# A change to a kernel

A Trainium2 kernel in raw Bass. Each change is traced through the code before it is run; then its result is given, and at the end why.

## The inputs

The reference program's inputs, by name, type and shape:

~~~text
L0_attn_x: float32 [4, 512, 256]
L0_attn_Wq: float32 [256, 2048]
L0_attn_Wkv: float32 [256, 1024]
L0_attn_Wo: float32 [2048, 256]
L0_ffn_SU_ug: float32 [256]
L0_ffn_SU_dp: float32 [1024]
L0_ffn_Wscale_ug: float32 [2048]
L0_ffn_Wscale_dp: float32 [256]
L0_ffn_W_up: float32 [1024, 256]
L0_ffn_W_gate: float32 [1024, 256]
L0_ffn_W_down: float32 [256, 1024]
L1_attn_w_attn: float32 [256, 768]
L1_attn_w_proj: float32 [256, 256]
L1_ffn_w_gate: float32 [256, 8]
L1_ffn_w_gate_up: float32 [8, 256, 256]
L1_ffn_w_down: float32 [8, 128, 256]
L1_ffn_w_sh_gate_up: float32 [256, 1024]
L1_ffn_w_sh_down: float32 [512, 256]
~~~

## The kernel

This version passes the check below. Parts that the changes do not touch are left out, as marked.

~~~python
from contextlib import ExitStack
import numpy as np
import concourse.bass as bass
from concourse import mybir
ALU = mybir.AluOpType
ACT = mybir.ActivationFunctionType
F32 = mybir.dt.float32
BF16 = mybir.dt.bfloat16
F32R = mybir.dt.float32r
U32 = mybir.dt.uint32
AX = mybir.AxisListType.X
P = 128
B, T, D = 4, 512, 256
TT = T // P
KC = D // P
HQ, HK, DH = 32, 8, 64
G0 = HK
H1, D1 = 16, 16
HEADS = 4
G1 = H1 // HEADS
INTER = 1024
MT = INTER // P
E, TOPK, I_MOE, I_SH = 8, 2, 128, 512
SH = I_SH // P
# ... lines 25 to 29 left out
PROB_AT = [0, 128, 384, 768]
# ... lines 31 to 38 left out
        self.name, self.groups, self.dh, self.rope, self.shared_kv = name, groups, dh, rope, shared_kv
        self.rows = 64 if dh == 64 else 32
# ... lines 41 to 45 left out
        self.turned = self.q_tiles + 1
# ... lines 47 to 49 left out
FIRST = Attention("a0", G0, DH, True, True)
SECOND = Attention("a1", G1, D1, False, False)
def build(nc, x, Wq, Wkv, Wo, SU_ug, SU_dp, Ws_ug, Ws_dp, W_up, W_gate, W_down, w_attn, w_proj,
          w_router, w_gate_up, w_down, w_sh_gate_up, w_sh_down, c_ident, c_had, c_rope, c_mask, c_experts, c_rest, out):
    with ExitStack() as ctx:
        def sem(name):
            return ctx.enter_context(nc.semaphore(name))
        def sb(name, shape, dt=F32, at=ctx):
            return at.enter_context(nc.sbuf_tensor(name, shape, dt))
# ... lines 59 to 68 left out
        early_in, early_zeroed = sem("early_in"), sem("early_zeroed")
# ... lines 70 to 82 left out
        def norm_rows(dve, b, sums, sums_done, stats_done, var_ready, rstd_ready, normed):
# ... lines 84 to 94 left out
            for r in range(TT):
                at = x_all[:, b * TT + r, :]
# ... lines 97 to 101 left out
        def fetch_x(sp, stage, normed, fetch_more=None):
            sp.wait_ge(x_in, 16)
            with sp.Fori(0, B - 1) as b:
                if fetch_more:
                    fetch_more(sp, b)
                sp.wait_ge(x_turned, (stage * B + b) * KC + KC)
# ... lines 108 to 110 left out
            sp.wait_ge(x_turned, (stage * B + B) * KC)
            sp.wait_ge(normed, TT)
            sp.dma_start(x_cur[:], x_all[:, 0:TT, :]).then_inc(x_loaded, 16)
            sp.wait_ge(x_loaded, 16 * (B + 1) + stage * B * 16)
# ... lines 115 to 123 left out
        with ExitStack() as st:
            mask32 = sb("mask32", [P, P], F32, st)
            const_in = sem("const_in")
            with nc.Block() as block:
                @block.sync
                def _(sp):
                    sp.dma_start(ident[:], c_ident).then_inc(const_in, 16)
                    sp.dma_start(rest_rows[:], c_rest).then_inc(const_in, 16)
                    sp.dma_start(mask32[:], c_mask).then_inc(const_in, 16)
                    sp.dma_start(x_cur[:], x.rearrange("b (t p) d -> b p t d", p=P)[0]).then_inc(x_loaded, 16)
                @block.vector
                def _(dve):
                    dve.memset(half[:], -0.5)
# ... lines 137 to 143 stand in the diff
                def asem(name):
                    return sem(f"{a.name}_{name}")
                GR, NPV = a.groups, a.pv_groups
                NT = 3 * HEADS
                QK = HEADS + a.kv_heads
                out_tiles = GR * NPV
                width = max(a.cols, NARROW)
                w_qkv = [tmp(f"w_qkv{n}", [P, KC, GR, width], F32R) for n in range(2)]
                w_out = tmp("w_out", [P, out_tiles, D]) if out_weights is None else out_weights
                if a.rope:
                    rope = tmp("rope", [P, 2, TT, DH])
# ... lines 155 to 166 left out
                rowsum = tmp("rowsum", [P, 2, TT])
                rinv = tmp("rinv", [P, 2, TT])
                o_t = tmp("o_t", [P, out_tiles, T])
                if raw is None:
# ... lines 171 to 178 stand in the diff
                scored, maxed, exped, inverted, normalised = (
                    asem(n) for n in ("scored", "maxed", "exped", "inverted", "normalised"))
                turned, probs_t_ready, pv_done, o_ready = (
                    asem(n) for n in ("turned", "probs_t_ready", "pv_done", "o_ready"))
                out_done, sums, stats_done, var_ready, rstd_ready, normed = (
                    asem(n) for n in ("out_done", "sums", "stats_done", "var_ready", "rstd_ready", "normed"))
# ... lines 185 to 196 left out
                block = st.enter_context(nc.Block())
                def over_groups(eng, group):
                    with eng.Fori(0, B) as b:
                        group(b, 0, b * GR, True, False)
                        with eng.Fori(1, GR - 1) as g:
                            group(b, g, b * GR + g, False, False)
                        group(b, GR - 1, b * GR + (GR - 1), False, True)
# ... lines 204 to 210 stand in the diff
                @block.tensor
                def _(pe):
                    def project(i, t, g):
                        pe.wait_ge(qk_read, i * TT + t + C_PROJ)
# ... lines 215 to 222 left out
                    def turn_qk(i, after=None):
                        if a.rope:
                            pe.wait_ge(qk_ready, i * TT + TT + C_QK)
                        else:
                            pe.wait_ge(qk_read, i * TT + TT + C_PROJ)
                        for n in range(a.turned):
                            at = 0 if n else HEADS
                            at += (n - 1) * a.per_tile if n else 0
                            if after is not None:
                                pe.wait_ge(probs_t_ready, after * NT + 3 * 2 + n + 1 + C_PT)
                            for t in range(TT):
                                src = qk[:, t, at:at + a.per_tile, :].rearrange("p h r -> p (h r)")
                                mm = pe.transpose(t_bank[n][:, t * P:(t + 1) * P], src, ident[:])
                            mm.then_inc(qk_turned, 1)
                    def score(i, h):
                        pe.wait_ge(qk_t_ready, i * a.stacks + (2 + h if a.shared_kv else 2))
                        at = 0 if a.q_stacks > 1 else h * a.rows
                        rows = P if a.q_stacks > 1 else a.rows
                        for c, tiles in enumerate(SCORE_BANKS):
                            pe.wait_ge(exped, i * NT + 3 * (h - 1) + c + 1 + C_EXP)
                            for t, col in tiles:
                                n = (t + 1) * P
                                wide = max(n, NARROW)
                                for m in range(2):
                                    pe.matmul(s_bank[c][:, col:col + wide],
                                              q_t[at:at + rows, h if a.q_stacks > 1 else 0, t * P:(t + 1) * P],
                                              k_t[m][at:at + rows, 0:wide], start=(m == 0), stop=False)
                                mm = pe.matmul(s_bank[c][:, col + n - P:col + n], ident16[:], mask16[:],
                                               start=False, stop=True)
                            mm.then_inc(scored, 1)
                    def turn(i, h, after_qk=None):
                        pe.wait_ge(normalised, i * HEADS + h + 1)
                        for c, tiles in enumerate(TURN_BANKS):
# ... lines 256 to 263 left out
                            mm.then_inc(turned, 1)
                    def pv(i, n):
                        pe.wait_ge(probs_t_ready, i * NT + 3 * (n + 1) * a.per_tile + C_PT)
                        pe.wait_ge(v_ready, i + 1 + C_V)
                        pe.wait_ge(o_ready, i * NPV + n + C_O)
                        for kt in range(TT):
                            for h in range(n * a.per_tile, (n + 1) * a.per_tile):
                                at = (h % a.per_tile) * a.rows
# ... lines 272 to 276 left out
                    def group(b, g, i, first, last):
# ... lines 278 to 292 left out
                        if last:
                            pe.wait_ge(x_t_ready, (stage * B + b + 2) * KC)
# ... lines 295 to 303 left out
                        else:
                            project(i + 1, 1, ng)
                            score(i, 2)
                            project(i + 1, 2, ng)
# ... lines 308 to 316 stand in the diff
                        score(i + 1, 0)
                        if last:
                            turn(i, 3, i + 1)
                            score(i + 1, 1)
                            pv(i, NPV - 1)
                            pe.wait_ge(o_ready, i * NPV + NPV + C_O)
                            pe.wait_ge(qk_read, (i + 2) * TT + C_PROJ)
                            pe.wait_ge(v_read, (i + 2) * TT + C_PROJ)
                            pe.wait_ge(out_loaded, 16 * (stage == 0) + 1)
# ... lines 326 to 332 left out
                    pe.sem_inc(turned, C_TURN)
                    pe.sem_inc(pv_done, C_PV)
                    pe.sem_inc(out_done, C_OUT)
                    pe.sem_inc(out_loaded, 1)
# ... lines 337 to 339 left out
                    pe.wait_ge(w_split, 1)
# ... lines 341 to 343 left out
                    pe.wait_ge(w_split, GR)
# ... lines 345 to 348 left out
                def _(act):
# ... lines 350 to 355 left out
                    def round_qk(i, n):
                        act.wait_ge(qk_turned, i * a.turned + n + 1 + C_TURNQK)
# ... lines 358 to 362 left out
                        else:
                            act.activation(signed[:], t_bank[n][:], ACT.Copy, scale=rest_rows[:, 1:2]).then_inc(
                                qk_rounded, 1)
                    def exp(i, h, banks=range(3)):
                        act.wait_ge(turned, i * NT + 3 * (h - 2) + 3 + C_TURN)
                        for c, tiles in [(c, SCORE_BANKS[c]) for c in banks]:
                            act.wait_ge(maxed, i * NT + 3 * h + c + 1)
                            for t, col in tiles:
                                w, s = (t + 1) * P, STAT_AT[t]
                                e = act.activation(probs[:, h % 2, PROB_AT[t]:PROB_AT[t] + w], s_bank[c][:, col:col + w],
                                                   ACT.Exp, bias=nmax[:, h % 2, s:s + 1],
                                                   accum_out=rowsum[:, h % 2, s:s + 1])
                            e.then_inc(exped, 1)
                    def take_turned(i, h):
                        if h % a.per_tile == 0:
                            act.wait_ge(pv_done, (i - 1) * NPV + h // a.per_tile + 1 + C_PV)
                        for c, w in enumerate(TURN_WIDTH):
                            act.wait_ge(turned, i * NT + 3 * h + c + 1 + C_TURN)
                            act.copy(probs_t[:, h, 512 * c:512 * c + w], t_bank[c][:, 0:w]).then_inc(probs_t_ready, 1)
                    def take_pv(b, g, i, n):
                        act.wait_ge(pv_done, i * NPV + n + 1 + C_PV)
                        act.wait_ge(out_done, b * 2 + C_OUT)
                        act.copy(o_t[:, g * NPV + n, :], pv_bank[:]).then_inc(o_ready, 1)
                    def group(b, g, i, first, last):
# ... lines 387 to 402 left out
                        else:
                            read_v(i + 1, 0)
                            take_turned(i, 0)
                            read_v(i + 1, 1)
                            exp(i, 2)
                            read_v(i + 1, 2)
# ... lines 409 to 418 stand in the diff
                        if last:
                            exp(i + 1, 0)
                            take_turned(i, 3)
                            exp(i + 1, 1)
                            take_pv(b, g, i, NPV - 1)
# ... lines 424 to 426 left out
                    act.sem_inc(probs_t_ready, C_PT)
                    def round_weights(g):
                        act.activation(w_qkv[0][:, :, g, 0:HEADS * a.dh], w_raw[:, :, g, 0:HEADS * a.dh], ACT.Copy, scale=scale)
# ... lines 430 to 443 stand in the diff
                    exp(0, 1)
                    over_groups(act, group)
                @block.vector
                def _(dve):
                    def take_qk(i, t):
                        dve.wait_ge(projected, i * TT + t + 1)
                        src = misc[:, 0:a.qk_cols].rearrange("p (h d) -> p h d", h=QK)
                        if not a.rope:
                            if t == 0:
                                dve.wait_ge(qk_turned, i * a.turned + C_TURNQK)
                            dve.tensor_copy(qk[:, t, :, 0:a.dh], src)
                            dve.tensor_copy(qk[:, t, :, a.dh:], src).then_inc(qk_read, 1)
# ... lines 456 to 465 left out
                        dve.tensor_tensor(by_sin[:, :, hd:DH], src[:, :, 0:hd], sin_hi, ALU.mult).then_inc(qk_read, 1)
                    def maxima(i, h):
                        for c, tiles in enumerate(SCORE_BANKS):
                            dve.wait_ge(scored, i * NT + 3 * h + c + 1)
                            for t, col in tiles:
                                s = STAT_AT[t]
                                m = dve.tensor_reduce(nmax[:, h % 2, s:s + 1], s_bank[c][:, col:col + (t + 1) * P], AX,
                                                      ALU.max, negate=True)
                            m.then_inc(maxed, 1)
                    def normalise(i, h):
# ... lines 476 to 478 left out
                        for t in reversed(range(TT)):
                            s = STAT_AT[t]
                            at = probs[:, h % 2, PROB_AT[t]:PROB_AT[t] + (t + 1) * P]
# ... lines 482 to 498 left out
                    def group(b, g, i, first, last):
# ... lines 500 to 506 left out
                        if last:
                            rest_x(dve, stage * B + b + 1, t_bank)
                            take_qk(i + 1, 0)
                        if not first:
                            normalise(i, 1)
                            take_qk(i + 1, 1)
                        maxima(i, 2)
                        if first:
                            take_qk(i + 1, 1)
# ... lines 516 to 524 stand in the diff
                            if NPV == 2:
                                rest_qk(i + 1, 2)
                            maxima(i + 1, 1)
                            normalise(i + 1, 0)
                            normalise(i + 1, 1)
                            for n, src in enumerate((misc, pv_bank)):
# ... lines 531 to 537 left out
                    if a.rows != a.dh:
                        dve.memset(v_next[:, :, :, a.dh:], 0.0).then_inc(padded, 1)
                    else:
                        dve.sem_inc(padded, 1)
                    def rest_weights(g):
                        q = slice(0, HEADS * a.dh)
                        dve.wait_ge(w_rounded, g + 1)
                        dve.scalar_tensor_tensor(w_qkv[1][:, :, g, q], w_raw[:, :, g, q], scale,
                                                 w_qkv[0][:, :, g, q].bitcast(F32), ALU.mult, ALU.subtract)
                        dve.tensor_tensor(w_qkv[1][:, :, g, HEADS * a.dh:], w_raw[:, :, g, HEADS * a.dh:],
# ... lines 548 to 554 stand in the diff
                    for g in range(1, GR):
                        rest_weights(g)
                    for n in range(a.turned):
                        rest_qk(0, n)
                    dve.wait_ge(x_in, 16)
                    maxima(0, 0)
                    maxima(0, 1)
# ... lines 562 to 565 left out
                def _(pool):
                    def add_rotated(i, t):
                        pool.wait_ge(qk_read, i * TT + t + 1 + C_PROJ)
                        if t == 0:
                            pool.wait_ge(qk_turned, i * a.turned + C_TURNQK)
# ... lines 571 to 574 left out
                    def place_v(i):
                        pool.wait_ge(v_read, i * TT + TT + C_PROJ)
                        pool.wait_ge(pv_done, i * NPV + C_PV)
                        pool.sem_inc(passed, 1)
                        pool.tensor_copy(v[:], v_next[:]).then_inc(v_ready, 1)
                    def group(b, g, i, first, last):
# ... lines 581 to 584 left out
                        if split_more and (first or last):
                            split_more(pool, b, last)
# ... lines 587 to 589 left out
                    if split_more:
                        pool.sem_inc(w2_split, 1)
                    pool.sem_inc(v_ready, C_V)
                    if a.rope:
# ... lines 594 to 614 stand in the diff
        def prepare_first(f_up, f_gate, f_down):
            with ExitStack() as st:
                def tmp(name, shape, dt=F32):
                    return sb(name, shape, dt, st)
# ... lines 619 to 645 stand in the diff
                        for r in range(KC):
                            dve.tensor_scalar(wd_rows[:, r, :], wd_rows[:, r, :], ws_dp[:, r:r + 1], None,
                                              ALU.mult).then_inc(prep_scaled, 1)
                        dve.tensor_scalar(su_ug[:], su_ug[:], D ** -0.5, None, ALU.mult).then_inc(prep_dve, 1)
                        dve.tensor_scalar(su_dp[:], su_dp[:], 0.5 * INTER ** -0.5, None, ALU.mult).then_inc(prep_dve, 1)
                        dve.wait_ge(prep_out, 12)
                        src, dst, n = wd_t, wd_t2, 0
                        h = 1
                        while h < MT:
# ... lines 655 to 660 left out
                            src, dst, h, n = dst, src, 2 * h, n + 1
                        dve.wait_ge(prep_dve, 2)
                        for i in range(2):
                            for kc in range(KC):
                                for c in range(INTER // 512):
# ... lines 666 to 668 left out
                                    at = slice(c * 512, (c + 1) * 512)
# ... lines 670 to 680 left out
                    def _(act):
                        for n in range(8):
                            i, kc, c = n // 4, (n // 2) % 2, n % 2
                            act.wait_ge(prep_turned, n + 1)
                            act.copy(w_t[:, kc, i * INTER + c * 512:i * INTER + (c + 1) * 512],
                                     bank[n % 4][:]).then_inc(prep_out, 1)
                        for n in range(4):
                            act.wait_ge(prep_turned, 8 + n + 1)
                            act.copy(wd_t[:, 2 * n:2 * n + 2, :].rearrange("p c d -> p (c d)"), bank[n % 4][:]).then_inc(prep_out, 1)
                        act.wait_ge(prep_dve, 2)
                        for i in range(2):
                            for kc in range(KC):
                                for c in range(INTER // 512):
                                    n = (i * KC + kc) * 2 + c
                                    act.wait_ge(prep_had, n + 1)
                                    act.activation((f_up, f_gate)[i][0][:, kc, c * 512:(c + 1) * 512], bank[4 + n % 2][:],
                                                   ACT.Copy, scale=su_ug[:, kc:kc + 1]).then_inc(prep_rounded, 1)
                        for c in range(MT):
                            act.wait_ge(prep_had, 8 + c // 2 + 1)
                            act.activation(f_down[0][:, c, :], bank[4 + (c // 2) % 2][:, (c % 2) * D:(c % 2) * D + D],
                                           ACT.Copy, scale=su_dp[:, c:c + 1]).then_inc(prep_rounded, 1)
                    @block.tensor
                    def _(pe):
                        for n in range(8):
                            i, kc, c = n // 4, (n // 2) % 2, n % 2
                            pe.wait_ge(prep_scaled, i * MT + c * 4 + 4)
                            if n >= 4:
                                pe.wait_ge(prep_out, n - 3)
# ... lines 709 to 711 left out
                            mm.then_inc(prep_turned, 1)
                        pe.wait_ge(prep_scaled, 2 * MT + KC)
                        for n in range(4):
                            pe.wait_ge(prep_out, 8 + n - 3)
# ... lines 716 to 718 left out
                            mm.then_inc(prep_turned, 1)
                        pe.wait_ge(prep_out, 8)
# ... lines 721 to 737 left out
        def feed_forward(name, stage, units, experts, unit_weights, down, store, w_router=None, zero_early=None, fetch_early=None):
            with ExitStack() as st:
                def tmp(n, shape, dt=F32):
                    return sb(f"{name}_{n}", shape, dt, st)
                def fsem(n):
                    return sem(f"{name}_{n}")
                steps = experts + 1
# ... lines 745 to 751 stand in the diff
                top_at = tmp("top_at", [P, TT, 8], U32)
                top_atf = tmp("top_atf", [P, TT, 8])
                gap = tmp("gap", [P, TT])
# ... lines 755 to 762 left out
                                      "rounded", "hidden_ready"))
                out_done, sums, stats_done, var_ready, rstd_ready, normed, stored = (
                    fsem(n) for n in ("out_done", "sums", "stats_done", "var_ready", "rstd_ready",
# ... lines 766 to 771 stand in the diff
                C_LOGITS = 1
                ROUTER_OWN = 4 * TT + 5
                block = st.enter_context(nc.Block())
                @block.sync
                def _(sp):
                    if fetch_early:
                        fetch_early(sp)
                    fetch_x(sp, stage, normed)
                    if store:
                        with sp.Fori(0, B) as b:
                            sp.wait_ge(normed, b * TT + TT)
                            sp.dma_start(out[bass.ds(b, 1), :, :].rearrange("b (t p) d -> p (b t) d", p=P),
                                         x_all[:, bass.ts(b, TT), :]).then_inc(stored, 16)
                        sp.wait_ge(stored, 16 * B)
                @block.tensor
# ... lines 787 to 793 stand in the diff
                                    mm = pe.matmul(x_bank[0][:, t * E:(t + 1) * E], x_t[s][:, kc, t * P:(t + 1) * P],
                                                   w_router[m][:, kc, :], start=(s, m, kc) == terms[0],
                                                   stop=(s, m, kc) == terms[-1])
                            mm.then_inc(routed, 1)
                        def hide(u):
                            pe.wait_ge(product_ready, b * units + u - 2 + 1 + C_UNIT)
                            for dst, which, done in ((gate_bank, 0, gate_done), (up_bank, 1, up_done)):
                                terms = [(s, m, kc) for s, m in PARTS for kc in range(KC)]
                                for s, m, kc in terms:
                                    mm = pe.matmul(dst[u % 2][:], unit_weights(s, u, kc, which), x_t[m][:, kc, :],
                                                   start=(s, m, kc) == terms[0], stop=(s, m, kc) == terms[-1])
                                mm.then_inc(done, 1)
                        def descend(step):
                            parts = [step] if step < experts else list(range(experts, units))
                            pe.wait_ge(hidden_ready, b * units + parts[-1] + 1 + C_HID)
                            for n in range(2):
                                pe.wait_ge(sums, b * TT * steps + (step - 1) * TT + 2 * n + 2 + C_SUM)
                                for t in (2 * n, 2 * n + 1):
                                    terms = [(s, m, u) for u in parts for s, m in PARTS]
                                    for s, m, u in terms:
                                        mm = pe.matmul(out_bank[n][:, (t % 2) * D:(t % 2) * D + D],
# ... lines 815 to 825 stand in the diff
                        descend(steps - 1)
                @block.scalar
                def _(act):
                    with act.Fori(0, B) as b:
                        def round_hidden(u):
                            act.wait_ge(product_ready, b * units + u + 1 + C_UNIT)
                            act.copy(hidden[0][:, u % RING, :], product[:, u % 2, :]).then_inc(rounded, 1)
                        for u in range(units):
                            act.wait_ge(gate_done, b * units + u + 1)
                            act.wait_ge(product_ready, b * units + u - 2 + 1 + C_UNIT)
# ... lines 836 to 842 stand in the diff
                        round_x(act, stage * B + b + 1, x_bank)
                @block.vector
                def _(dve):
# ... lines 846 to 848 left out
                    with dve.Fori(0, B) as b:
                        def route():
# ... lines 851 to 884 left out
                        def gate(u):
                            dve.wait_ge(tanh_done, b * units + u + 1)
                            dve.scalar_tensor_tensor(gated[:, u % 2, :], tanh[:, u % 2, :], 1.0, gate_bank[u % 2][:],
                                                     ALU.add, ALU.mult).then_inc(gated_done, 1)
                            dve.wait_ge(gated_done, b * units + u + 1)
                            dve.wait_ge(up_done, b * units + u + 1)
                            dve.wait_ge(hidden_ready, b * units + u - 2 + 1 + C_HID)
                            dve.tensor_tensor(product[:, u % 2, :], gated[:, u % 2, :], up_bank[u % 2][:],
                                              ALU.mult).then_inc(product_ready, 1)
                        def gather(step):
                            for n in range(2):
                                dve.wait_ge(out_done, b * 2 * steps + 2 * step + n + 1)
                                if step:
                                    dve.wait_ge(sums, b * TT * steps + (step - 1) * TT + 2 * n + 2 + C_SUM)
                                for t in (2 * n, 2 * n + 1):
                                    so_far = x_all[:, b * TT + t, :]
                                    src = out_bank[n][:, (t % 2) * D:(t % 2) * D + D]
                                    if experts and step == experts:
                                        s = dve.scalar_tensor_tensor(so_far, src, 0.5, so_far, ALU.mult, ALU.add)
                                    elif step < experts:
                                        s = dve.scalar_tensor_tensor(so_far, src, combine[:, t, step:step + 1], so_far,
                                                                     ALU.mult, ALU.add)
# ... lines 907 to 919 stand in the diff
                @block.gpsimd
                def _(pool):
                    if zero_early:
                        zero_early(pool)
                    pool.sem_inc(hidden_ready, C_HID)
                    with pool.Fori(0, B) as b:
                        for u in range(units):
                            pool.wait_ge(rounded, b * units + u + 1)
# ... lines 928 to 934 stand in the diff
        def zero_second(pool):
            pool.memset(raw_second, 0.0).then_inc(early_zeroed, 1)
            pool.memset(out_second, 0.0).then_inc(early_zeroed, 1)
        def load_second(sp):
            sp.wait_ge(early_zeroed, 2)
            w_raw = raw_second.rearrange("p (k g c) -> p k g c", k=KC, g=G1)
            for kc in range(KC):
                for s in range(3):
                    sp.dma_start(w_raw[:, kc, :, s * n1:(s + 1) * n1],
                                 w_attn[kc * P:(kc + 1) * P, s * D:(s + 1) * D].rearrange("p (g c) -> p g c", c=n1)
                                 ).then_inc(early_in, 16)
            for j in range(HEADS):
                sp.dma_start(out_second[32 * j:32 * j + D1, :, :],
                             w_proj.rearrange("(g j d) n -> j d g n", j=HEADS, d=D1)[j]).then_inc(early_in, 16)
# ... lines 949 to 966 left out
        w2_loaded, w2_rounded, w2_split, router_loaded = (sem(n) for n in ("w2_loaded", "w2_rounded", "w2_split", "router_loaded"))
        def fetch_experts(sp, b):
# ... lines 969 to 977 left out
            for (lo, hi), src in zip(KINDS, sources):
                sp.dma_start(w2_raw[:, lo // B:hi // B, :], src).then_inc(w2_loaded, 16)
        def split_experts(pool, b, last):
# ... lines 981 to 983 left out
            for lo, hi in kinds:
                at = bass.ds(b * ((hi - lo) // B) + lo, (hi - lo) // B)
                pool.sem_inc(passed, 1)
                pool.tensor_copy(w2[0][:, at, :], w2_raw[:, lo // B:hi // B, :])
            pool.tensor_copy(w_router2[0][:], w_router_raw[:]).then_inc(w2_rounded, 1)
            pool.wait_ge(w2_rounded, b * 2 + last + 1)
            for lo, hi in kinds:
                at = bass.ds(b * ((hi - lo) // B) + lo, (hi - lo) // B)
# ... lines 992 to 998 stand in the diff
            at = which * I_SH + (u - E) * P
            return w2[n][:, AT_SHARED + at // D * KC + kc, at % D:at % D + P]
        feed_forward("f1", 3, E + SH, E, expert_weights, lambda n, u: w2[n][:, AT_DOWN + u, :], True, w_router2)
# ... lines 1002 to 1004 left out
def constants():
    had = np.ones((1, 1), np.float32)
    while had.shape[0] < P:
        had = np.block([[had, had], [had, -had]])
# ... lines 1009 to 1011 left out
    rope = np.stack([np.concatenate([cos, cos], 1), np.concatenate([-sin, sin], 1)]).astype(np.float32)
# ... lines 1013 to 1034 left out
~~~

## The check

Each version is built for the chip and then run in the instruction-level simulator with its race detector on. The run must end, and the outputs must be finite and agree with the reference within bounds. A version can fail by a data race, a semaphore race, a deadlock, NaN or inf, wrong values, a read of memory that it has not written, or a refusal by the build. The simulator fills memory that was never written with NaN and refuses most reads of bytes that still belong to an earlier tile. The race detector takes semaphore waits and drains, with what follows from them, as order. Queue order serves between TensorE's matmuls and transposes, except in the row-tile case below; on another engine it does not order a compute instruction's write after an earlier compute instruction's read, whatever the distance. It also counts as data races, when nothing orders them, two engines on one PSUM bank and 32-partition quadrant, reads included; two matmuls from different row tiles of one tiling mode into one bank and quadrant; and two Pool instructions in which different Q7 cores both read or both write the same 16 partitions, the cores being counted from each operand's start partition. A wait on an engine's compute instruction covers its earlier compute instructions. Most reads of SBUF or PSUM bytes last written under another tensor's name are refused, padding included.

## Change 1, to the kernel above

~~~diff
--- before.py
+++ after.py
@@ -137,7 +137,7 @@
                     dve.wait_ge(const_in, 16 * 3)
                     dve.tensor_copy(ident16[:], ident[:])
                     dve.tensor_copy(mask16[:], mask32[:])
-        def attention(a, stage, load_weights, loads, raw, out_weights, scale, fetch_more=None, split_more=None):
+        def attention(a, stage, load_weights, first_loads, loads, raw, out_weights, scale, fetch_more=None, split_more=None):
             with ExitStack() as st:
                 def tmp(name, shape, dt=F32):
                     return sb(f"{a.name}_{name}", shape, dt, st)
@@ -171,8 +171,8 @@
                     raw = o_t[:].rearrange("p k t -> p (k t)")[:, 0:KC * GR * width]
                 w_raw = raw.rearrange("p (k g c) -> p k g c", k=KC, g=GR)
                 s_bank, t_bank, pv_bank, misc = bank[0:3], bank[3:6], bank[6], bank[7]
-                loaded, out_loaded, padded, w_rounded, w_split = (
-                    asem(n) for n in ("loaded", "out_loaded", "padded", "w_rounded", "w_split"))
+                loaded, others_loaded, out_loaded, padded, w_rounded, w_split = (
+                    asem(n) for n in ("loaded", "others_loaded", "out_loaded", "padded", "w_rounded", "w_split"))
                 projected, qk_read, v_read, qk_ready, v_ready = (
                     asem(n) for n in ("projected", "qk_read", "v_read", "qk_ready", "v_ready"))
                 qk_turned, qk_rounded, qk_t_ready = asem("qk_turned"), asem("qk_rounded"), asem("qk_t_ready")
@@ -204,7 +204,7 @@
                 @block.sync
                 def _(sp):
                     if load_weights:
-                        load_weights(sp, w_raw, w_out, rope, loaded, out_loaded)
+                        load_weights(sp, w_raw, w_out, rope, loaded, others_loaded, out_loaded)
                     if fetch_more:
                         fetch_more(sp, None)
                     fetch_x(sp, stage, normed, fetch_more if split_more else None)
@@ -308,9 +308,12 @@
                             turn(i, 1)
                             project(i + 1, 3, ng)
                             turn(i, 2)
-                        score(i, 3)
-                        turn_qk(i + 1, i)
-                        if NPV == 2:
+                        if NPV == 1:
+                            turn_qk(i + 1, i)
+                            score(i, 3)
+                        else:
+                            score(i, 3)
+                            turn_qk(i + 1, i)
                             if first:
                                 pe.wait_ge(sums, b * TT + C_SUM)
                             pv(i, 0)
@@ -409,10 +412,11 @@
                             take_turned(i, 1)
                             read_v(i + 1, 3)
                             take_turned(i, 2)
-                        exp(i, 3, [0, 1])
+                        if NPV == 2:
+                            exp(i, 3, [0, 1])
                         round_qk(i + 1, 0)
                         round_qk(i + 1, 1)
-                        exp(i, 3, [2])
+                        exp(i, 3, [2] if NPV == 2 else [0, 1, 2])
                         if NPV == 2:
                             take_pv(b, g, i, 0)
                             round_qk(i + 1, 2)
@@ -430,14 +434,15 @@
                         act.copy(w_qkv[0][:, :, g, HEADS * a.dh:], w_raw[:, :, g, HEADS * a.dh:]).then_inc(w_rounded, 1)
                     if stage == 0:
                         round_x(act, 0, t_bank)
-                        act.wait_ge(loaded, loads)
-                    else:
-                        act.wait_ge(early_in, loads)
+                    act.wait_ge(loaded if stage == 0 else early_in, first_loads)
+                    round_weights(0)
                     act.wait_ge(padded, 1)
-                    for g in range(GR):
-                        round_weights(g)
                     for t in range(TT):
                         read_v(0, t)
+                    if stage == 0:
+                        act.wait_ge(others_loaded, loads)
+                    for g in range(1, GR):
+                        round_weights(g)
                     for n in range(a.turned):
                         round_qk(0, n)
                     exp(0, 0)
@@ -516,9 +521,12 @@
                         take_qk(i + 1, 2)
                         normalise(i, 2)
                         take_qk(i + 1, 3)
-                        maxima(i, 3)
+                        if NPV == 2:
+                            maxima(i, 3)
                         rest_qk(i + 1, 0)
                         rest_qk(i + 1, 1)
+                        if NPV == 1:
+                            maxima(i, 3)
                         normalise(i, 3)
                         maxima(i + 1, 0)
                         if last:
@@ -548,7 +556,7 @@
                                           w_qkv[0][:, :, g, HEADS * a.dh:].bitcast(F32), ALU.subtract).then_inc(w_split, 1)
                     if stage == 0:
                         rest_x(dve, 0, t_bank)
-                        dve.wait_ge(loaded, loads)
+                        dve.wait_ge(loaded, first_loads)
                     rest_weights(0)
                     for t in range(TT):
                         take_qk(0, t)
@@ -594,21 +602,33 @@
                         for t in range(TT):
                             add_rotated(0, t)
                     over_groups(pool, group)
-        def load_first(sp, w_qkv, w_out, rope, loaded, out_loaded):
+        def load_first(sp, w_qkv, w_out, rope, loaded, others_loaded, out_loaded):
             qd = HEADS * DH
-            for kc in range(KC):
-                rows = slice(kc * P, (kc + 1) * P)
-                sp.dma_start(w_qkv[:, kc, :, 0:qd], Wq[rows, :].rearrange("p (g c) -> p g c", c=qd)).then_inc(loaded, 16)
-                sp.dma_start(w_qkv[:, kc, :, qd:qd + DH],
-                             Wkv[rows, 0:HK * DH].rearrange("p (g c) -> p g c", c=DH)).then_inc(loaded, 16)
-                sp.dma_start(w_qkv[:, kc, :, qd + DH:],
-                             Wkv[rows, HK * DH:].rearrange("p (g c) -> p g c", c=DH)).then_inc(loaded, 16)
             sp.dma_start(rope[:], c_rope.rearrange("s (t p) d -> p s t d", p=P)).then_inc(loaded, 16)
+            for groups, done in ((slice(0, 1), loaded), (slice(1, G0), others_loaded)):
+                for kc in range(KC):
+                    rows = slice(kc * P, (kc + 1) * P)
+                    for src, first, n, at in ((Wq, 0, qd, 0), (Wkv, 0, DH, qd), (Wkv, HK * DH, DH, qd + DH)):
+                        sp.dma_start(w_qkv[:, kc, groups, at:at + n],
+                                     src[rows, first + groups.start * n:first + groups.stop * n].rearrange(
+                                         "p (g c) -> p g c", c=n)).then_inc(done, 16)
             sp.dma_start(x_all[:], x.rearrange("b (t p) d -> p (b t) d", p=P)).then_inc(x_in, 16)
             sp.dma_start(w_out[:], Wo.rearrange("(k p) n -> p k n", p=P)).then_inc(out_loaded, 16)
         w_rows = early[:, 0:2 * MT * D].rearrange("p (r k) -> p r k", k=D)
         wd_rows = early[:, 2 * MT * D:].rearrange("p (r k) -> p r k", k=INTER)
+        FIRST_ROWS = 3 + 5
+        had = sb("had", [P, 2, P])
+        ws_ug = sb("ws_ug", [P, 2 * MT])
+        ws_dp = sb("ws_dp", [P, KC])
+        su_ug = sb("su_ug", [P, KC])
+        su_dp = sb("su_dp", [P, MT])
         def fetch_rows(sp, _):
+            sp.dma_start(had[:], c_had.rearrange("s p k -> p s k")).then_inc(early_in, 16)
+            with nc.allow_non_contiguous_dma(reason="small vectors to columns"):
+                sp.dma_start(ws_ug[:], Ws_ug.rearrange("(r p) -> p r", p=P)).then_inc(early_in, 16)
+                sp.dma_start(ws_dp[:], Ws_dp.rearrange("(r p) -> p r", p=P)).then_inc(early_in, 16)
+                sp.dma_start(su_ug[:], SU_ug.rearrange("(r p) -> p r", p=P)).then_inc(early_in, 16)
+                sp.dma_start(su_dp[:], SU_dp.rearrange("(r p) -> p r", p=P)).then_inc(early_in, 16)
             sp.dma_start(w_rows[:, 0:MT, :], W_up.rearrange("(r p) k -> p r k", p=P)).then_inc(early_in, 16)
             sp.dma_start(w_rows[:, MT:2 * MT, :], W_gate.rearrange("(r p) k -> p r k", p=P)).then_inc(early_in, 16)
             sp.dma_start(wd_rows, W_down.rearrange("(r p) k -> p r k", p=P)).then_inc(early_in, 16)
@@ -619,27 +639,12 @@
                 w_t = tmp("w_t", [P, KC, 2 * INTER])
                 wd_t = tmp("wd_t", [P, MT, D])
                 wd_t2 = tmp("wd_t2", [P, MT, D])
-                had = tmp("had", [P, 2, P])
-                ws_ug = tmp("ws_ug", [P, 2 * MT])
-                ws_dp = tmp("ws_dp", [P, KC])
-                su_ug = tmp("su_ug", [P, KC])
-                su_dp = tmp("su_dp", [P, MT])
-                prep_in, prep_scaled, prep_turned, prep_out = (sem(f"prep_{s}") for s in ("in", "scaled", "turned", "out"))
+                prep_scaled, prep_turned, prep_out = (sem(f"prep_{s}") for s in ("scaled", "turned", "out"))
                 prep_had, prep_mixed, prep_dve, prep_rounded = (sem(f"prep_{s}") for s in ("had", "mixed", "dve", "rounded"))
                 with nc.Block() as block:
-                    @block.sync
-                    def _(sp):
-                        sp.dma_start(had[:], c_had.rearrange("s p k -> p s k")).then_inc(prep_in, 16)
-                        with nc.allow_non_contiguous_dma(reason="small vectors to columns"):
-                            sp.dma_start(ws_ug[:], Ws_ug.rearrange("(r p) -> p r", p=P)).then_inc(prep_in, 16)
-                            sp.dma_start(ws_dp[:], Ws_dp.rearrange("(r p) -> p r", p=P)).then_inc(prep_in, 16)
-                            sp.dma_start(su_ug[:], SU_ug.rearrange("(r p) -> p r", p=P)).then_inc(prep_in, 16)
-                            sp.dma_start(su_dp[:], SU_dp.rearrange("(r p) -> p r", p=P)).then_inc(prep_in, 16)
-                    N_IN = 16 * 5
                     @block.vector
                     def _(dve):
-                        dve.wait_ge(early_in, 16 * 3)
-                        dve.wait_ge(prep_in, N_IN)
+                        dve.wait_ge(early_in, 16 * FIRST_ROWS)
                         for r in range(2 * MT):
                             dve.tensor_scalar(w_rows[:, r, :], w_rows[:, r, :], ws_ug[:, r:r + 1], None,
                                               ALU.mult).then_inc(prep_scaled, 1)
@@ -745,7 +750,7 @@
                 tanh = tmp("tanh", [P, 2, T])
                 gated = tmp("gated", [P, 2, T])
                 product = tmp("product", [P, 2, T])
-                RING = units if not experts else SH
+                RING = units if not experts else SH + 2
                 hidden = [tmp(f"hidden{n}", [P, RING, T], F32R) for n in range(2)]
                 logits = tmp("logits", [P, TT, E])
                 top = tmp("top", [P, TT, 8])
@@ -766,6 +771,8 @@
                                       "normed", "stored"))
                 routed, gap_ready, gap_exped, router_own, logits_read = (
                     fsem(n) for n in ("routed", "gap_ready", "gap_exped", "router_own", "logits_read"))
+                behind = {u: u - 2 for u in range(2, experts)} if experts else {}
+                behind.update({units - 2: experts - 2, units - 1: experts - 1} if experts else {})
                 C_UNIT = 2
                 C_HID = 2
                 C_SUM = TT
@@ -787,7 +794,7 @@
                 def _(pe):
                     with pe.Fori(0, B) as b:
                         pe.wait_ge(x_t_ready, (stage * B + b) * KC + KC)
-                        if experts:
+                        def logit():
                             for t in range(TT):
                                 terms = [(s, m, kc) for s, m in PARTS for kc in range(KC)]
                                 for s, m, kc in terms:
@@ -815,11 +822,12 @@
                                                        hidden[s][:, u % RING, t * P:(t + 1) * P], down(m, u),
                                                        start=(s, m, u) == terms[0], stop=(s, m, u) == terms[-1])
                                 mm.then_inc(out_done, 1)
-                        hide(0)
-                        for u in range(1, units):
+                        for u in range(units):
                             hide(u)
-                            if u <= experts:
-                                descend(u - 1)
+                            if experts and u == 1:
+                                logit()
+                            if u in behind:
+                                descend(behind[u])
                         if experts:
                             pe.wait_ge(logits_read, b + 1 + C_LOGITS)
                         turn_x(pe, stage * B + b + 1, x_bank)
@@ -836,7 +844,7 @@
                             act.activation(tanh[:, u % 2, :], gate_bank[u % 2][:], ACT.Tanh, scale=0.5).then_inc(tanh_done, 1)
                             if u:
                                 round_hidden(u - 1)
-                            if experts and u == 0:
+                            if experts and u == 1:
                                 act.wait_ge(gap_ready, b + 1)
                                 act.activation(gap_exp[:], gap[:], ACT.Exp).then_inc(gap_exped, 1)
                         round_hidden(units - 1)
@@ -907,13 +915,12 @@
                                     else:
                                         s = dve.tensor_tensor(so_far, src, so_far, ALU.add)
                                     s.then_inc(sums, 1)
-                        if experts:
-                            route()
-                        gate(0)
-                        for u in range(1, units):
+                        for u in range(units):
                             gate(u)
-                            if u <= experts:
-                                gather(u - 1)
+                            if experts and u == 1:
+                                route()
+                            if u in behind:
+                                gather(behind[u])
                         rest_x(dve, stage * B + b + 1, x_bank)
                         gather(steps - 1)
                         norm_rows(dve, b, sums, b * TT * steps + TT * steps + C_SUM, stats_done, var_ready, rstd_ready, normed)
@@ -928,7 +935,7 @@
                             pool.tensor_tensor(hidden[1][:, u % RING, :], product[:, u % 2, :],
                                                hidden[0][:, u % RING, :].bitcast(F32), ALU.subtract).then_inc(hidden_ready, 1)
                         root(pool, b, var_ready, rstd_ready)
-        attention(FIRST, 0, load_first, 16 * 7, None, None, DH ** -0.5, fetch_rows)
+        attention(FIRST, 0, load_first, 16 * (1 + 3 * KC), 16 * 3 * KC, None, None, DH ** -0.5, fetch_rows)
         n1 = HEADS * D1
         raw_second = early[:, 0:KC * G1 * NARROW]
         out_second = early[:, 2 * MT * D:2 * MT * D + G1 * D].rearrange("p (g n) -> p g n", n=D)
@@ -992,7 +999,7 @@
                 pool.tensor_tensor(w2[1][:, at, :], w2_raw[:, lo // B:hi // B, :], w2[0][:, at, :].bitcast(F32), ALU.subtract)
             pool.tensor_tensor(w_router2[1][:], w_router_raw[:], w_router2[0][:].bitcast(F32),
                                ALU.subtract).then_inc(w2_split, 1)
-        attention(SECOND, 2, None, 16 * (3 + 10), raw_second, out_second, D1 ** -0.5, fetch_experts, split_experts)
+        attention(SECOND, 2, None, 16 * (FIRST_ROWS + 10), None, raw_second, out_second, D1 ** -0.5, fetch_experts, split_experts)
         def expert_weights(n, u, kc, which):
             if u < E:
                 return w2[n][:, u * KC + kc, which * I_MOE:(which + 1) * I_MOE]
~~~

### Trace

**1. The hunks, in order.**
- `attention` gains `first_loads`. A semaphore `others_loaded` is added and passed to `load_weights`.
- PE group: for `NPV == 1`, `turn_qk(i + 1, i)` now precedes `score(i, 3)`. Touches `t_bank`, `s_bank`, `q_t`, `k_t`, `qk_turned`, `scored`.
- ACT group: for `NPV == 1`, all of `exp(i, 3)` follows both `round_qk(i + 1, ...)`.
- ACT preamble: group 0's weights are rounded first, then `read_v(0, t)`, then the other groups.
- DVE group: for `NPV == 1`, `maxima(i, 3)` follows `rest_qk(i + 1, 0)` and `rest_qk(i + 1, 1)`. The preamble waits for `first_loads`.
- `load_first` is split into group 0 and groups 1 to 7.
- `had`, `ws_ug`, `ws_dp`, `su_ug` and `su_dp` become long-lived and load in `fetch_rows` on `early_in`. `prep_in` goes.
- `feed_forward`: `RING` becomes 6 for experts. `behind` delays descend and gather. Logits, route and the gap exponential move behind unit 1.
- Call sites: load counts change.

**2. Load counts.** `load_first` increments `loaded` once for rope and 3*KC = 6 times for group 0: 7*16 = 112. The call gives `16 * (1 + 3 * KC)` = 112. `others_loaded` gets 6*16 = 96, and the call gives 96. Column ranges: for the V part, `first` is 512 and n is 64, so group 0 takes 512:576 and groups 1 to 7 take 576:1024. Shapes match the destination slices. DVE has no direct wait on `others_loaded`, but `rest_weights(g)` waits `w_rounded >= g + 1`, which ACT increments for g >= 1 only after `act.wait_ge(others_loaded, loads)`. That line orders both readers.

**3. Can the new ACT preamble stall?** ACT rounds group 0, then waits for V projections. DVE runs `rest_weights(0)`, then all four `take_qk(0, t)`, and only then `rest_weights(1)`. PE has `pe.wait_ge(w_split, 1)` before `w_split, GR`. Since DVE already needed all four projections before `w_split` could reach 2, the projections must lie before the second PE wait. `read_v` uses those same projections, so no cycle appears. `padded` is still waited before `v_next` is written.

**4. Prep constants.** `fetch_rows` increments `early_in` 5 + 3 = 8 times, to 128. DVE waits `16 * FIRST_ROWS` = 128. PE reaches `had` behind `prep_scaled` and `prep_out`, both downstream of that wait, and ACT reads `su_ug` and `su_dp` after `prep_dve >= 2`. For SECOND, `load_second` adds 6 + 4 = 10, total 18*16 = 288, equal to `16 * (FIRST_ROWS + 10)`. The removed `prep_in` has no remaining waiter.

**5. Expert order.** units = 12, experts = 8. `behind` is 2→0, 3→1, ..., 7→5, 10→6, 11→7; the final step is 8. Every step occurs once and in order, so the `out_done` and `sums` targets stay consistent. Step 6 at u=10 needs the sums of step 5, gathered at u=7; step 7 needs `gather(6)`, issued at u=10. Neither forms a cycle. With `experts` 0, `behind` is empty and the old order remains.

**6. Does the six-slot ring overwrite live hidden rows?** Unit 6 takes slot 0. `round_hidden(6)` waits for `gate(6)`, which DVE issues after `gather(3)` has waited for its `out_done`; descend(0) is done. Unit 8 replaces unit 2 and unit 10 replaces unit 4, both behind `gather(5)`. Unit 11 replaces unit 5, behind `gather(6)`. Units 6 and 7 stay in slots 0 and 1 until descended at u=10 and 11, since units 8 to 11 take slots 2 to 5. The next batch's `round_hidden(0)` comes after `gather(8)`. Safe.

**7. Router timing.** PE: hide(0), hide(1), logits. Neither hide needs route. DVE: gate(0), gate(1), route. ACT at u=1 computes tanh(1), rounds unit 0 (product 0 exists), then waits `gap_ready`. So route can proceed, and `combine` precedes `gather(0)` at u=2. The logits use `x_bank[0]`; `logits_read` is waited before `turn_x`. No cycle and no printed bank overlap. The interior of route is left out.

**8. Space.** Permanent growth is 1024 + 64 + 8 + 8 + 32 = 1136 bytes per partition. The f1 ring grows by 2 tiles * 2 slots * 2048 = 8192 bytes. The total cannot be formed from the printed lines.

**9. Transposes before the last score, SECOND.** Does `turn_qk(i + 1, i)` overwrite a live `t_bank`? It waits `probs_t_ready >= i * NT + 7 + n + C_PT`, so ACT has copied bank n of head 2's turn. The banks are free. `turn(i, 3)` comes after `score(i + 1, 0)`, which waits `qk_t_ready` for the new operands. Also safe.

**10. What about the operands that the transposes feed?** `score(i, 3)` reads `q_t[at:at + rows, 0, ...]` at rows 96 to 127 and `k_t[m][at:at + rows, 0:wide]`. Neither index contains i or a parity, so group i+1 goes into the same bytes. Formerly PE issued `score(i, 3)` first; `mm.then_inc(qk_turned, 1)` came later, and a wait on it covered the score. DVE also passed `maxima(i, 3)`, hence `scored >= i * 12 + 12`, before `rest_qk(i + 1, ...)`.

**11. The new order with numbers.** Take i = 1, turned = 2. PE raises `qk_turned` to 4 (+ constant) and then starts `score(1, 3)`, whose last increment makes `scored` 24. ACT `round_qk(2, 0)` waits only `qk_turned >= 3 + C_TURNQK` in the printed line. Its last preceding score dependence is head 2. DVE, after `take_qk(2, 3)`, enters `rest_qk(2, 0)` having passed `maxima(1, 2)`, which gives `scored >= 21`, not 24. `maxima(1, 3)` is now behind it. PE's queue order holds PE alone; it does not hold a DVE or ACT write after a later PE read.

**12. Could another wait close it?** `exp(1, 3)` is behind both roundings, and `normalise(1, 2)` reaches only head 2. The score's own wait, `qk_t_ready >= i * a.stacks + 2`, is met by the old operands and does not hold the new writer. A wait on `scored` inside `rest_qk` or `round_qk` would close it; these bodies are partly left out (358-362 and within 482-498). No printed wait does so, and the old order made such a wait redundant. The write of `k_t`/`q_t` for i+1 against the head 3 read is therefore left unordered.

**13. Is a cycle created instead?** `score(i, 3)` needs `exped` of head 2, already issued. `rest_qk` needs ACT's rounding, which precedes `exp(i, 3)`. Everything advances, so a hang is not expected.

**14. Weighing.** Load counts, prep constants, ring and router close. The open fault is the single-buffered `q_t`/`k_t`, overwritten while head 3's score of the previous group has yet to read them. Wrong values would follow too, but the race detector should report the unordered pair first. The reservation is a possible `scored` wait in the omitted conversion lines. The forecast is a data race in the second attention.

Verdict before the run: it fails with a data race (chance of passing: 38 in 100).

### Result

The version failed with a data race.

~~~text
RaceCondition: Single-core race (core 0)
WRITE(a1_k_t0) without proper synchronization with prior op READ(a1_k_t0) which is PE instruction #5835, but this WRITE is only synchronized with PE instructions through #5830.
Prior Instruction I-3851 :  PE Matmult wait:S[a1_exped]>=R[PE_tmp_3835] out=[dt.float32@bank0_set:[[512, 128], [1, 512]]] in=[dt.float32r@a1_k_t0_set+49152:[[512, 32], [1, 512]], dt.float32r@a1_q_t_set+49536:[[512, 32], [1, 128]]] start_tensor_calc=True stop_tensor_calc=False tile_size=(32, 128) tile_position=(96, 0) 
Current Instruction I-4691 : ACT TensorCopy wait:S[a1_qk_turned]>=R[Activation_tmp_4688] out=[dt.float32r@a1_k_t0_set:[[512, 128], [1, 512]]] in=[dt.float32@bank3_set:[[512, 128], [1, 512]]]  update:S[a1_qk_rounded]++1
~~~

## Trying a fix

Steps 10 to 12 found it: #5835 is head 3's read of `a1_k_t0` (`tile_position=(96, 0)`), and I-4691 is `round_qk` waiting only `a1_qk_turned`, covering PE through #5830. A `scored` wait before ACT's first rounding keeps the new order and likely guards `rest_qk` through `qk_rounded`.

~~~diff
--- before.py
+++ after.py
@@ -415,4 +415,6 @@
                         if NPV == 2:
                             exp(i, 3, [0, 1])
+                        else:
+                            act.wait_ge(scored, i * NT + NT)
                         round_qk(i + 1, 0)
                         round_qk(i + 1, 1)
~~~

The last increment of `score(i, 3)` makes `scored` exactly `i * NT + NT`, so both roundings follow every head 3 read. That score needs only older operands and head 2's exponentials, already issued by ACT, so no cycle forms. DVE's writes rest on a likely `qk_rounded` wait in left-out lines. The second feed-forward's new order and ring may still hide a fault, though its printed waits close. Chance of passing: 83 in 100.

The patched version passed the check.

The run confirms that one `scored` wait in ACT's group closes the reported race and that no left-out line turns it into a hang; the patched version was not run on a chip. It cures the fault: TensorE still transposes first. For `NPV == 1` it gives up rounding group i + 1 while `score(i, 3)` still runs. That `rest_qk` waits for `qk_rounded` is a guess at left-out lines; the run agrees, but does not show which wait serves.

## Why change 1 failed

The rule is from the check's text: a wait on an engine's compute instruction covers its earlier compute instructions, and so not a later read. Before the change `score(i, 3)` was issued ahead of the transposes, so ACT's wait on `qk_turned` covered it.

A chip can be harmed: the skill overview says engines run in parallel and synchronize only through semaphores, so ACT may overwrite keys still to be read. The failing version was not run on a chip.

The trace in hindsight. Steps 10 to 12 decided it.

Step 11 is false in "PE raises `qk_turned` to 4" and "`qk_turned >= 3 + C_TURNQK`". With its own turned = 2, `round_qk(2, 0)` waits for 2 * 2 + 0 + 1 = 5 plus the constant, and `turn_qk(2, 1)` brings the count to 6. The order argument survives. Its 21 and 24 for `scored` are right.

Step 12 rested on left-out lines; the message settles that no wait there orders the ACT write. Its "inside `rest_qk` or `round_qk` would close it" is too wide: the reported write is ACT's, so a `scored` wait in DVE's `rest_qk` alone would not order it. Step 3 inferred the TensorE preamble order, and step 7 left route's interior open. The patched version keeps both parts and passed, which supports them in the simulator.

To carry over. When an engine's producer of the next group's operands is moved ahead of its last reader of the old ones, check whether the writer's wait still covers that reader. If the operand buffer has one copy, waits on the moved producer no longer do.
